# A change to a kernel

A Trainium2 kernel in raw Bass. Each change is traced through the code before it is run; then its result is given, and at the end why.

## The inputs

From the reference program:

~~~python
kernel_name = 'mk_cond_seq_d2_seqx_r2_47a4c6'
~~~

The reference program's inputs, by name, type and shape:

~~~text
x: float32 [8, 512, 512]
cond_2048: float32 [8, 1024]
mask_BxS_ik0: int32 [8, 512]
L0_cond_norm_scale: float32 [512]
L0_cond_norm_bias: float32 [512]
L0_cond_Wq: float32 [512, 512]
L0_cond_bq: float32 [512]
L0_cond_Wk: float32 [512, 512]
L0_cond_bk: float32 [512]
L0_cond_Wv: float32 [512, 512]
L0_cond_bv: float32 [512]
L0_cond_film_emb_W: float32 [1024, 1024]
L0_cond_film_emb_b: float32 [1024]
L0_cond_film_norm_scale: float32 [512]
L0_cond_film_norm_bias: float32 [512]
L0_cond_film_out_W: float32 [512, 512]
L0_cond_film_out_b: float32 [512]
L1_cond_ln1_g: float32 [512]
L1_cond_ln1_b: float32 [512]
L1_cond_Wqkv: float32 [512, 1536]
L1_cond_bqkv: float32 [1536]
L1_cond_Wproj: float32 [512, 512]
L1_cond_bproj: float32 [512]
L1_cond_W_ada: float32 [1024, 1536]
L1_cond_b_ada: float32 [1536]
L1_cond_W_in: float32 [512, 2048]
L1_cond_W_conv: float32 [1024, 1, 4]
L1_cond_b_conv: float32 [1024]
L1_cond_W_x: float32 [1024, 96]
L1_cond_W_dt: float32 [64, 1024]
L1_cond_b_dt: float32 [1024]
L1_cond_A_log: float32 [1024, 16]
L1_cond_D_param: float32 [1024]
L1_cond_W_out: float32 [1024, 512]
L1_cond_ln2_g: float32 [1024]
L1_cond_ln2_b: float32 [1024]
L1_cond_W_full: float32 [1024, 512]
L1_cond_b_full: float32 [512]
~~~

## The kernel

This version passes the check below. Parts that the changes do not touch are left out, as marked.

~~~python
from contextlib import ExitStack
import numpy as np
import concourse.bass as bass
from concourse import mybir
ALU = mybir.AluOpType
ACT = mybir.ActivationFunctionType
F32 = mybir.dt.float32
I32 = mybir.dt.int32
AX = mybir.AxisListType.X
P = 128
B, T, D, E = 8, 512, 512, 1024
TT, DC, EC = T // P, D // P, E // P
# ... lines 13 to 15 left out
IC = DI // P
# ... lines 17 to 21 left out
VECTORS = [
# ... lines 23 to 25 left out
    ("L1_cond_b_conv", 0, IC), ("L1_cond_b_dt", 0, IC), ("L1_cond_D_param", 0, IC),
# ... lines 27 to 45 left out
class Ring:
    def __init__(self, banks, full, emptied, order):
        self.banks, self.full, self.emptied = banks, full, emptied
# ... lines 49 to 56 left out
    def at(self, *key):
        return self.place[key] + 1
# ... lines 59 to 64 left out
def build(nc, a, out):
    ctx = ExitStack()
    with ctx:
# ... lines 68 to 76 left out
        space = ctx.enter_context(nc.psum_tensor("bank", [P, 8, 512], F32))
        bank = [space[:, i, :] for i in range(8)]
# ... lines 79 to 84 left out
        def col(name, c):
            return cols[:, COL[name] + c:COL[name] + c + 1]
        early = ctx.enter_context(ExitStack())
        w_l0, w_l1 = sb("w_l0", [P, 4 * DC * D]), sb("w_l1", [P, 4 * DC * D], c=early)
        W, at = {}, 0
        for name, place, n in [(k, w_l0, D) for k in ("L0_cond_Wk", "L0_cond_Wq", "L0_cond_Wv", "L0_cond_film_out_W")] + [
                ("L1_cond_Wqkv", w_l1, 3 * D), ("L1_cond_Wproj", w_l1, D)]:
            at = at if place is w_l0 or name.endswith("Wproj") else 0
            W[name] = place[:, at:at + DC * n].rearrange("p (c n) -> p c n", n=n)
            at += DC * n
        w_a, w_b = w_l0[:, 0:2 * DC * D], w_l0[:, 2 * DC * D:4 * DC * D]
        wide = {"xr": w_a.rearrange("p (c n) -> p c n", n=DI), "z": w_b.rearrange("p (c n) -> p c n", n=DI),
                "out": w_a.rearrange("p (c n) -> p c n", n=D), "full": w_b.rearrange("p (c n) -> p c n", n=D)}
        arrived = {name: sem("arrived_" + name) for name in list(W) + ["xr", "z", "out", "full"]}
# ... lines 99 to 101 left out
        def load_wide(eng, name):
            src = {"xr": a["L1_cond_W_in"][:, 0:DI], "z": a["L1_cond_W_in"][:, DI:2 * DI],
                   "out": a["L1_cond_W_out"], "full": a["L1_cond_W_full"]}[name]
            eng.dma_start(wide[name], src.rearrange("(c p) n -> p c n", p=P)).then_inc(arrived[name], 16)
        with early:
            X = sb("X", [P, TT, D], c=early)
            setup(nc, a, bank, ident, cols, bq8, aneg, convw, per_batch, gate_d, X, load, arrived)
            attend(nc, a, bank, ident, cols, col, bq8, per_batch, x1_d, xm_d, attn_d, X, W, load, load_wide, arrived)
        mix(nc, a, out, space, bank, ident, col, aneg, convw, x1_d, xm_d, attn_d, gate_d, b_d, wide, load_wide, arrived)
def setup(nc, a, bank, ident, cols, bq8, aneg, convw, per_batch, gate_d, X, load, arrived):
    ctx = ExitStack()
    with ctx:
# ... lines 114 to 138 left out
        with nc.Block() as block:
# ... lines 140 to 196 left out
            def _(dve):
# ... lines 198 to 219 left out
                for i, (g, bb, sc, sh, at_a, at_b) in enumerate((
# ... lines 221 to 223 left out
                    for at, v in ((at_a, g), (at_b, bb)):
                        for c in range(DC):
                            last = nc.vector.tensor_scalar(per_batch[:, :, at + c], scale1[:, i, c, :],
# ... lines 227 to 230 left out
def attend(nc, a, bank, ident, cols, col, bq8, per_batch, x1_d, xm_d, attn_d, X, W, load, load_wide, arrived):
    ctx = ExitStack()
    with ctx:
# ... lines 234 to 293 left out
        with nc.Block() as block:
# ... lines 295 to 342 left out
            def _(act):
# ... lines 344 to 347 left out
                def inv_std(n, i):
# ... lines 349 to 351 left out
                    nc.scalar.activation(rs[:], rt[:], ACT.Exp, scale=-0.5).then_inc(ln_r0, 1)
                def l0(n, g):
                    if S_TURN_X <= g < S_TURN_X + DC:
                        c = g - S_TURN_X
                        act.wait_ge(t1_full, n * T1 + T1_X + c + 1)
                        nc.scalar.activation(NT[:, c, :], turn_bank[c % 2][:], ACT.Identity, scale=col("L0_cond_norm_scale", c),
                                             bias=col("L0_cond_norm_bias", c)).then_inc(t1_done, 1)
# ... lines 359 to 363 left out
                    if S_E <= g < S_E + TT:
# ... lines 365 to 368 left out
                        nc.scalar.activation(H[:, t, :], turn_bank[t % 2][:], ACT.Identity,
                                             scale=cur[:, VALID + t:VALID + t + 1]).then_inc(t1_done, 1)
# ... lines 371 to 376 left out
                    if g == S_TURN_Y:
                        for c in range(DC):
                            act.wait_ge(t1_full, n * T1 + T1_Y + c + 1)
                            nc.scalar.activation(NT[:, c, :], turn_bank[c % 2][:], ACT.Silu, scale=cur[:, FILM_A + c:FILM_A + c + 1],
# ... lines 381 to 384 left out
                    if S_TURN_X1 <= g < S_TURN_X1 + DC // 2:
                        if g == S_TURN_X1:
                            act.wait_ge(xm_out, n * 16)
                        for c in range(2 * (g - S_TURN_X1), 2 * (g - S_TURN_X1) + 2):
                            act.wait_ge(t1_full, n * T1 + T1_X1 + c + 1)
                            nc.scalar.activation(XM[:, c, :], turn_bank[c % 2][:], ACT.Identity, scale=cur[:, LN1_A + c:LN1_A + c + 1],
                                                 bias=cur[:, LN1_B + c:LN1_B + c + 1]).then_inc(t1_done, 1)
                def l1(b, n):
                    act.preload_act_table_set(EXP_AND_LN)
                    for i in range(2 * DC):
# ... lines 395 to 397 left out
                        if i < DC:
                            nc.scalar.activation(Q2[:, i, :], qk_bank[i % 2][:], ACT.Identity, scale=DH1 ** -0.5,
                                                 bias=bq8[:, i:i + 1]).then_inc(t2_done, 1)
                        else:
                            nc.scalar.activation(K2[:, i - DC, :], qk_bank[i % 2][:], ACT.Identity,
                                                 bias=col("L1_cond_bqkv", i)).then_inc(t2_done, 1)
# ... lines 404 to 419 left out
                    for c in range(DC):
                        act.wait_ge(t2_full, b * T2 + T2_O + c + 1)
                        nc.scalar.activation(Q2[:, c, :], qk_bank[c % 2][:], ACT.Identity).then_inc(t2_done, 1)
# ... lines 423 to 429 left out
            def _(dve):
# ... lines 431 to 454 left out
                def l0(n, g):
# ... lines 456 to 458 left out
                    if S_K <= g < S_K + DC:
# ... lines 460 to 463 left out
                        nc.vector.scalar_tensor_tensor(out=KT[:, c, :], in0=m1_bank[c % 2][:], scalar=col("L0_cond_bk", c),
# ... lines 465 to 674 left out
                    for h in range(H1):
                        for k in range(TT):
                            if h + 1 < H1:
                                scores(h + 1, k)
                            pe.wait_ge(pexp, b * SC + (h + 1) * TT)
                            pe.wait_ge(pt_done, b * PTN + h * TT + k)
                            for t in range(TT):
                                last = nc.tensor.transpose(pt_bank[:, t * P:(t + 1) * P], PR[:, h % 2, t, k * P:(k + 1) * P], ident[:])
                            last.then_inc(pt_full, 1)
                            if n is not None:
                                l0(n, 1 + h * TT + k)
                        pe.wait_ge(pt_done, b * PTN + (h + 1) * TT)
                        pe.wait_ge(o_done, b * O + O_PV + h)
                        for t in range(TT):
                            for k in range(TT):
                                last = nc.tensor.matmul(o_bank[:, t * DH1:(t + 1) * DH1], PT[:, k, t * P:(t + 1) * P],
                                                        V2[:, k, h * DH1:(h + 1) * DH1], start=(k == 0), stop=(k == TT - 1))
                        last.then_inc(o_full, 1)
                    pe.wait_ge(o_done, b * O + O_PV + H1)
                    if n is not None:
                        pe.wait_ge(t1_done, (n + 1) * T1)
                    for c in range(DC):
                        pe.wait_ge(t2_done, b * T2 + T2_O + max(c - 1, 0))
                        turn(qk_bank[c % 2], H2, c).then_inc(t2_full, 1)
                    pe.wait_ge(t2_done, b * T2 + T2)
                    for t in range(TT):
                        pe.wait_ge(o_done, b * O + O_P + max(t - 1, 0))
                        product(vp_bank[t % 2], lambda k: Q2[:, k, t * P:(t + 1) * P], lambda k: wproj[:, k, :]).then_inc(o_full, 1)
                pe.wait_ge(blocks_done, P // DH0)
                for name in ("L0_cond_Wk", "L0_cond_Wq", "L0_cond_Wv", "L0_cond_film_out_W"):
                    pe.wait_ge(arrived[name], 16)
                l0_alone(l0, 0)
                for name in ("L1_cond_Wqkv", "L1_cond_Wproj"):
                    pe.wait_ge(arrived[name], 16)
                for b in range(B - 1):
                    l1(b, b + 1)
                l1(B - 1, None)
def mix(nc, a, out, space, bank, ident, col, aneg, convw, x1_d, xm_d, attn_d, gate_d, b_d, wide, load_wide, arrived):
    ctx = ExitStack()
    with ctx:
        def sem(name):
            return ctx.enter_context(nc.semaphore(name))
        def sb(name, shape, dt=F32):
            return ctx.enter_context(nc.sbuf_tensor(name, shape, dt))
        HC, UC = IC // 2, IC // 4
        UNITS, SLOTS, DEEP = 2 * N, 2 * N, 6
        TURNED, ADDED = (N + 1) * TT, (N - 1) * TT
        w_x = sb("w_x", [P, IC, XD])
        w_dt = sb("w_dt", [RANK, DI])
        bias_full = sb("bias_full", [P, D])
        gate = sb("gate", [P, D])
        XM = sb("XM2", [P, DC, T])
        U = sb("U", [P, IC, T])
        G = sb("G", [P, IC, T])
        ZS = sb("ZS", [P, 3, HC, T])
        delta = sb("delta", [P, IC, T])
        DU = sb("DU", [P, IC, T])
        brep = sb("brep", [P, 3, T])
        HS = sb("HS", [P, DEEP, UC, T])
        acc = sb("acc", [P, TT, HC * P])
        comb = sb("comb", [P, TT, 2 * D])
        e_abs = sb("e_abs", [P, HC, T])
        xdbl = sb("xdbl", [XD, T])
        C = sb("C", [P, 2, TT, N])
        stats = sb("stats2", [P, TT, 2, 6])
        mv, rs, rt, veps = sb("mv2", [P, TT, 2]), sb("rs2", [P, TT]), sb("rt2", [P, TT]), sb("veps2", [P, TT])
        nmr, minus1, spare = sb("nmr", [P, TT]), sb("minus1", [P, 1]), sb("spare2", [P, 1])
        small_in, bias_in, gate_in, xm_in = sem("small_in"), sem("b_full_in"), sem("gate_in"), sem("xm_in")
        attn_in, x1_in, out_done = ([sem(f"{k}{i}") for i in range(TT)] for k in ("attn_in", "x1_in", "out_done"))
        brep_in = [sem(f"brep_in{i}") for i in range(3)]
        b_out = sem("b_out")
        conv0, u_done = sem("conv0"), sem("u_done")
        sp_abs, sp_exp, sp_w, sp_w1, sp_ln = sem("sp_abs"), sem("sp_exp"), sem("sp_w"), sem("sp_w1"), sem("sp_ln")
        corr_w, corr_done, delta_done, du_done = sem("corr_w"), sem("corr_done"), sem("delta_done"), sem("du_done")
        zeroed, ud_done, z_done = sem("zeroed"), sem("ud_done"), sem("z_done")
        dA_done, scanned, dbu_done = sem("dA_done"), sem("scanned"), sem("dbu_done")
        yt_full, sum_begun, acc_done, tot_done, g_done = sem("yt_full"), sem("sum_begun"), sem("acc_done"), sem("tot_done"), sem("g_done")
        ln_var, ln_ln, ln_r0, ln_done, chat = sem("ln2_var"), sem("ln2_ln"), sem("ln2_r0"), sem("ln2_done"), sem("chat")
        silu_done, gate_done, out_ready = sem("silu2_done"), sem("gate_done"), sem("out_ready")
# ... lines 754 to 790 stand in the diff
            return ([((n, f"xr{PE_XR.get(s)}"), "dve")] * (s in PE_XR) + [((n, f"z{PE_Z.get(s)}"), "act")] * (s in PE_Z)
                    + [((n, "xd"), "dve")] * (PE_XD.get(s) == 0) + [((n, f"dt{PE_DT1.get(s)}"), "act")] * (s in PE_DT1)
                    + [((n, "C"), "dve")] * (s == PE_C))
        def tail_uses(p, s):
            return ([((p, f"o{t}"), "act") for t, k in [PE_O.get(s, (0, 1))] if k == 0]
                    + [((p, f"c{t}{'ab'[k]}"), "act") for t, k in [PE_CT.get(s, (0, 2))] if k < 2]
                    + [((p, f"f{t}"), "dve") for t, k in [PE_F.get(s, (0, 1))] if k == 0])
        def dt_uses(b, s):
            return [((b, f"dt{PE_DT0.get(s)}"), "act")] * (s in PE_DT0)
        order = [use for s in range(SLOTS) for use in front_uses(0, s)]
        for b in range(B):
            for s in range(SLOTS):
                order += (tail_uses(b - 1, s) if b else []) + dt_uses(b, s)
            for s in range(SLOTS):
                order += front_uses(b + 1, s) if b + 1 < B else []
        order += [use for s in range(SLOTS) for use in tail_uses(B - 1, s)]
        ring = Ring(bank[6:8], sem("ring_full"), {"act": sem("ring_act"), "dve": sem("ring_dve")}, order)
        def after(eng, s, value):
            if value > 0:
                eng.wait_ge(s, value)
        def place(u):
            return u // UNITS, u % UNITS // 2, u % 2
        def chunks(j, s):
            c = j % 2 * HC + s * UC
            return slice(c, c + UC)
        def zs(n, c):
            return ZS[:, (2 * n + c // HC) % 3, c % HC, :]
        def w1(n, c):
            return ZS[:, (2 * n + 1 + c // HC) % 3, c % HC, :]
        with nc.Block() as block:
            @block.sync
            def _(sp):
                def load_xm(n):
                    sp.dma_start(XM[:], xm_d[n]).then_inc(xm_in, 16)
                def store_b(n):
                    sp.wait_ge(*ring.done(n, "xd"))
                    sp.dma_start(b_d[n], xdbl[RANK:RANK + N, :]).then_inc(b_out, 16)
                def load_row(m):
                    b, n = m // (2 * N), m % N
                    if m >= 2 * N * B:
                        return
                    if m % (2 * N) == 0:
                        sp.wait_ge(b_out, (b + 1) * 16)
                    after(sp, dbu_done, 2 * (m - 2))
                    sp.dma_start(brep[:, m % 3, :], b_d[b, n:n + 1, :].to_broadcast([P, T])).then_inc(brep_in[m % 3], 16)
                def weights(name, *key):
                    sp.wait_ge(ring.full, ring.at(*key))
                    load_wide(sp, name)
                def load_attn(p, t):
                    after(sp, out_ready, (p - 1) * TT + t + 1)
                    sp.dma_start(comb[:, t, D:2 * D], attn_d[p, t * P:(t + 1) * P, :]).then_inc(attn_in[t], 16)
                def load_gate(p):
                    after(sp, out_ready, p * TT)
                    sp.dma_start(gate[:], gate_d[p:p + 1, :].to_broadcast([P, D])).then_inc(gate_in, 16)
                def front(n, s):
                    if s == SP_B:
                        store_b(n)
                def tail(p, s):
                    if s in SP_X1:
                        t = SP_X1[s]
                        sp.wait_ge(ring.full, ring.at(p, f"c{t}b"))
                        sp.dma_start(comb[:, t, D:2 * D], x1_d[p, t * P:(t + 1) * P, :]).then_inc(x1_in[t], 16)
                    if s in SP_STORE:
                        t = SP_STORE[s]
                        sp.wait_ge(out_ready, p * TT + t + 1)
                        sp.dma_start(out[p, t * P:(t + 1) * P, :], comb[:, t, 0:D]).then_inc(out_done[t], 16)
                def half0(b, p):
                    for s in range(SLOTS):
                        if s % 2 == 0:
                            load_row(b * 2 * N + s // 2 + 4)
                        if b and s == 0:
                            weights("full", b, "z7")
                        if b + 1 < B and s == SP_XM:
                            sp.wait_ge(ring.full, ring.at(b, "z7"))
                            load_xm(b + 1)
                        if p is not None:
                            tail(p, s)
                            if b + 1 < B and s == SP_XR:
                                weights("xr", p, "o3")
                def half1(b, n, p):
                    for s in range(SLOTS):
                        if s % 2 == 0:
                            load_row((b * 2 + 1) * N + s // 2 + 4)
                        if n is not None:
                            front(n, s)
                            if s == SP_OUT:
                                weights("out", n, "xr7")
                            if p is not None and s == SP_Z:
                                weights("z", p, "f3")
                        if p is not None:
                            tail(p, s + SLOTS)
                        if s == SP_GATE:
                            load_gate(b)
                        if s in SP_ATTN:
                            load_attn(b, SP_ATTN[s])
# ... lines 886 to 902 left out
            def _(pool):
# ... lines 904 to 924 left out
                def finish_delta(n, c):
# ... lines 926 to 931 left out
                    nc.gpsimd.tensor_tensor(DU[:, c, :], delta[:, c, :], U[:, c, :], ALU.mult).then_inc(du_done, 1)
                def front(n, s):
                    if s in POOL_CORR1:
                        correct(n, POOL_CORR1[s])
                    if s in POOL_DELTA1:
                        finish_delta(n, POOL_DELTA1[s])
                def tail(p, s):
                    if s in POOL_OUT:
                        t = POOL_OUT[s]
                        pool.wait_ge(gate_in, (p + 1) * 16)
                        pool.wait_ge(silu_done, p * TT + t + 1)
                        nc.gpsimd.tensor_tensor(comb[:, t, 0:D], comb[:, t, 0:D], gate[:], ALU.mult).then_inc(gate_done, 1)
                        pool.wait_ge(gate_done, p * TT + t + 1)
                        pool.wait_ge(x1_in[t], (p + 1) * 16)
                        nc.gpsimd.tensor_tensor(comb[:, t, 0:D], comb[:, t, 0:D], comb[:, t, D:2 * D], ALU.add).then_inc(out_ready, 1)
                def half0(b, p):
                    for s in range(SLOTS):
                        dbu(b * 2 * UNITS + s + 4)
                        if s in POOL_CORR0:
                            correct(b, POOL_CORR0[s])
                        if s in POOL_DELTA0:
                            finish_delta(b, POOL_DELTA0[s])
                        if p is not None:
                            tail(p, s)
                def half1(b, n, p):
                    for s in range(SLOTS):
                        if n is not None:
                            front(n, s)
                        dbu((b * 2 + 1) * UNITS + s + 4)
                        if p is not None:
                            tail(p, s + SLOTS)
                for s in range(SLOTS):
                    front(0, s)
                for u in range(4):
                    dbu(u)
                half0(0, None)
                for b in range(B - 1):
                    half1(b, b + 1, b - 1 if b else None)
                    half0(b + 1, b)
                half1(B - 1, None, B - 2)
                for s in range(LAST):
                    tail(B - 1, s)
            @block.scalar
            def _(act):
                def decay(u):
                    if u >= 2 * B * UNITS:
                        return
                    j, n, s = place(u)
                    if n == 0:
                        act.wait_ge(du_done, j * HC + s * UC + UC)
                    after(act, scanned, u - 1)
                    for i in range(UC):
                        c = j % 2 * HC + s * UC + i
                        last = nc.scalar.activation(dA[:, s, i, 1:T], delta[:, c, 1:T], ACT.Exp, scale=aneg[:, c, n:n + 1])
                    last.then_inc(dA_done, 1)
                def softplus(n, c):
                    i, half = n * IC + c, 2 * (n - 1) + c // HC
                    x, b_dt, e = ring.bank(n, f"dt{c}"), col("L1_cond_b_dt", c), e_abs[:, c % HC, :]
                    act.wait_ge(ring.full, ring.at(n, f"dt{c}"))
                    after(act, corr_done, i - HC + 1)
                    nc.scalar.activation(e, x[:], ACT.Abs, bias=b_dt).then_inc(sp_abs, 1)
                    after(act, dA_done, (half + 1) * UNITS)
                    nc.scalar.activation(delta[:, c, :], x[:], ACT.Relu, bias=b_dt).then_inc(ring.emptied["act"], 1)
                    act.wait_ge(sp_abs, i + 1)
                    nc.scalar.activation(e, e, ACT.Exp, scale=-1.0).then_inc(sp_exp, 1)
                    act.wait_ge(sp_exp, i + 1)
                    after(act, g_done, (2 * n + c // HC - 1) * HC)
                    nc.scalar.activation(w1(n, c), e, ACT.Identity, bias=1.0).then_inc(sp_w, 1)
                    act.wait_ge(sp_w, i + 1)
                    nc.scalar.activation(w1(n, c), w1(n, c), ACT.Identity, bias=minus1[:]).then_inc(sp_w1, 1)
                def log1p(n, pair):
                    act.preload_act_table_set(LN_NEAR_1)
                    for c in pair:
                        after(act, dbu_done, (2 * (n - 1) + c // HC + 1) * UNITS)
                        nc.scalar.activation(DU[:, c, :], e_abs[:, c % HC, :], ACT.Ln, bias=1.0).then_inc(sp_ln, 1)
                    act.preload_act_table_set(EXP_AND_LN)
                def set_sum(j):
                    b = j // 2
                    act.wait_ge(*ring.done(b, "C"))
                    for t in range(TT):
                        act.wait_ge(yt_full, j * TURNED + t + 1)
                        nc.scalar.activation(acc[:, t, :], y_bank[t % 2][:], ACT.Identity, scale=C[:, b % 2, t, 0:1]).then_inc(sum_begun, 1)
                def silu_z(n, pair):
                    for c in pair:
# ... lines 1016 to 1027 stand in the diff
                            nc.scalar.activation(U[:, c, :], U[:, c, :], ACT.Silu).then_inc(u_done, 1)
                        act.preload_act_table_set(EXP_AND_LN)
                    if s in ACT_CONV0:
                        c = ACT_CONV0[s]
                        act.wait_ge(ring.full, ring.at(n, f"xr{c}"))
                        after(act, du_done, (n - 1) * IC + c + 1)
                        if c < HC:
                            after(act, tot_done, (2 * n - 2) * HC + c + 1)
                        else:
                            after(act, ud_done, (n - 1) * HC + c - HC + 1)
                        nc.scalar.activation(U[:, c, :], ring.bank(n, f"xr{c}")[:], ACT.Identity, scale=convw[:, c, TAPS - 1:TAPS],
                                             bias=col("L1_cond_b_conv", c)).then_inc(conv0, 1)
                    if s in ACT_Z:
                        c = ACT_Z[s]
                        act.wait_ge(ring.full, ring.at(n, f"z{c}"))
                        after(act, g_done, (2 * n + c // HC - 2) * HC)
                        if c >= HC:
                            act.wait_ge(corr_done, n * IC + c - HC + 1)
                        nc.scalar.activation(zs(n, c), ring.bank(n, f"z{c}")[:], ACT.Identity).then_inc(ring.emptied["act"], 1)
                    if s in ACT_A1:
# ... lines 1048 to 1055 stand in the diff
                        act.wait_ge(ring.full, ring.at(p, f"o{t}"))
                        after(act, out_done[t], p * 16)
                        nc.scalar.activation(comb[:, t, 0:D], ring.bank(p, f"o{t}")[:], ACT.Identity).then_inc(ring.emptied["act"], 1)
                    if s in ACT_LN:
                        t = ACT_LN[s]
                        act.wait_ge(ln_var, p * TT + t + 1)
                        nc.scalar.activation(rt[:, t:t + 1], veps[:, t:t + 1], ACT.Ln).then_inc(ln_ln, 1)
                        act.wait_ge(ln_ln, p * TT + t + 1)
                        nc.scalar.activation(rs[:, t:t + 1], rt[:, t:t + 1], ACT.Exp, scale=-0.5).then_inc(ln_r0, 1)
                    if s in ACT_NORM:
                        t = ACT_NORM[s]
                        act.wait_ge(ln_done, p * TT + t + 1)
                        nc.scalar.activation(comb[:, t, :], comb[:, t, :], ACT.Identity, scale=rs[:, t:t + 1], bias=nmr[:, t:t + 1]).then_inc(chat, 1)
                    if s in ACT_CT:
                        t, k = ACT_CT[s]
                        use = f"c{t}{'ab'[k]}"
                        act.wait_ge(ring.full, ring.at(p, use))
                        for i in range(DC):
                            c = k * DC + i
                            last = nc.scalar.activation(G[:, c, t * P:(t + 1) * P], ring.bank(p, use)[:, i * P:(i + 1) * P], ACT.Identity,
                                                        scale=col("L1_cond_ln2_g", c), bias=col("L1_cond_ln2_b", c))
                        last.then_inc(ring.emptied["act"], 1)
                    if s in ACT_OUT:
                        for t in ACT_OUT[s]:
                            act.wait_ge(*ring.done(p, f"f{t}"))
                            nc.scalar.activation(comb[:, t, 0:D], comb[:, t, 0:D], ACT.Silu).then_inc(silu_done, 1)
                        act.preload_act_table_set(EXP_AND_LN)
                def half0(b, p):
                    for s in range(SLOTS):
                        decay(b * 2 * UNITS + s + 2)
                        if s == 1:
                            set_sum(b * 2)
                        if p is not None:
                            tail(p, s)
                        if s in ACT_A0:
# ... lines 1091 to 1098 stand in the diff
                        if s == 1:
# ... lines 1100 to 1109 stand in the diff
                    front(0, s)
                for u in range(2):
                    decay(u)
                half0(0, None)
                for b in range(B - 1):
                    half1(b, b + 1, b - 1 if b else None)
                    half0(b + 1, b)
                half1(B - 1, None, B - 2)
                for s in range(LAST):
                    tail(B - 1, s)
            @block.vector
            def _(dve):
                link_front, link_tail = Link(dve, own_front, IC * (TAPS - 2)), Link(dve, own_tail, 5 * TT)
                def scan(u):
                    if u >= 2 * B * UNITS:
                        return
                    dve.wait_ge(dA_done, u + 1)
                    dve.wait_ge(dbu_done, u + 1)
                    h = HS[:, u % DEEP].rearrange("p i t -> p (i t)")
                    nc.vector.tensor_tensor_scan(h, dA[:, u % 2].rearrange("p i t -> p (i t)"), h, 0.0, ALU.mult, ALU.add).then_inc(scanned, 1)
                def add(j, n, pair):
                    for t in pair:
                        dve.wait_ge(yt_full, j * TURNED + n * TT + t + 1)
                        nc.vector.scalar_tensor_tensor(out=acc[:, t, :], in0=y_bank[t % 2][:], scalar=C[:, j // 2 % 2, t, n:n + 1], in1=acc[:, t, :],
                                                       op0=ALU.mult, op1=ALU.add).then_inc(acc_done, 1)
                def total(j, pair):
                    b, q = j // 2, j % 2
                    for i in pair:
                        c, y = q * HC + i, y_bank[i % 2][:]
                        dve.wait_ge(yt_full, j * TURNED + N * TT + i + 1)
                        if q == 0:
                            nc.vector.scalar_tensor_tensor(out=y, in0=U[:, c, :], scalar=col("L1_cond_D_param", c), in1=y,
                                                           op0=ALU.mult, op1=ALU.add).then_inc(tot_done, 1)
                        else:
                            dve.wait_ge(ud_done, b * HC + i + 1)
                            nc.vector.tensor_tensor(y, y, G[:, c, :], ALU.add).then_inc(tot_done, 1)
                    for i in pair:
                        c = q * HC + i
                        if q == 0 and b:
                            dve.wait_ge(ring.full, ring.at(b - 1, "f3"))
                        dve.wait_ge(z_done, b * IC + c + 1)
                        dve.wait_ge(tot_done, j * HC + i + 1)
                        nc.vector.tensor_tensor(G[:, c, :], y_bank[i % 2][:], zs(b, c), ALU.mult).then_inc(g_done, 1)
                def front(n, s):
                    if s == 0:
                        link_front.begin(n)
                    if s in DVE_CONV:
                        c = DVE_CONV[s]
                        dve.wait_ge(ring.full, ring.at(n, f"xr{c}"))
                        dve.wait_ge(conv0, n * IC + c + 1)
                        for k in range(TAPS - 1):
                            lag = TAPS - 1 - k
                            y = U[:, c, lag:T]
                            last = nc.vector.scalar_tensor_tensor(out=y, in0=ring.bank(n, f"xr{c}")[:, 0:T - lag], scalar=convw[:, c, k:k + 1],
                                                                  in1=y, op0=ALU.mult, op1=ALU.add)
                            if k < TAPS - 2:
                                link_front(last)
                        last.then_inc(ring.emptied["dve"], 1)
                    if s == DVE_XD:
                        dve.wait_ge(ring.full, ring.at(n, "xd"))
                        after(dve, b_out, n * 16)
                        nc.vector.tensor_copy(xdbl[:], ring.bank(n, "xd")[0:XD, :]).then_inc(ring.emptied["dve"], 1)
                    if s == DVE_C:
                        dve.wait_ge(ring.full, ring.at(n, "C"))
                        nc.vector.tensor_copy(C[:, n % 2], ring.bank(n, "C")[:, 0:TT * XD].rearrange("p (t x) -> p t x", x=XD)[:, :, RANK + N:XD]).then_inc(
                            ring.emptied["dve"], 1)
                def tail(p, s):
                    if s == 0:
                        link_tail.begin(p)
                    if s in DVE_STATS:
                        t = DVE_STATS[s]
                        dve.wait_ge(attn_in[t], (p + 1) * 16)
                        nc.vector.bn_stats(stats[:, t, 1, :], comb[:, t, D:2 * D])
                        dve.wait_ge(*ring.done(p, f"o{t}"))
                        link_tail(nc.vector.bn_stats(stats[:, t, 0, :], comb[:, t, 0:D]))
                        nc.vector.memset(spare[:], 0.0)
                        link_tail(nc.vector.bn_aggr(mv[:, t, :], stats[:, t].rearrange("p s k -> p (s k)")))
                        nc.vector.tensor_scalar(veps[:, t:t + 1], mv[:, t, 1:2], EPS, None, ALU.add).then_inc(ln_var, 1)
                    if s in DVE_NEWTON:
                        t = DVE_NEWTON[s]
# ... lines 1190 to 1195 left out
                    if s in DVE_F:
                        t = DVE_F[s]
                        dve.wait_ge(ring.full, ring.at(p, f"f{t}"))
# ... lines 1199 to 1211 left out
                def half1(b, n, p):
                    for s in range(SLOTS):
# ... lines 1214 to 1216 left out
                        if n is not None:
                            front(n, s)
# ... lines 1219 to 1223 left out
                for s in range(SLOTS):
                    front(0, s)
# ... lines 1226 to 1237 left out
            def _(pe):
# ... lines 1239 to 1242 left out
                def y_free(j, k):
                    if k < 2:
                        after(pe, g_done, (j - 1) * HC + 3 + k)
                    elif k < TT + 2:
# ... lines 1247 to 1265 left out
                def front(n, s):
                    if s in PE_XR:
                        c = PE_XR[s]
                        if c == 0:
                            pe.wait_ge(xm_in, (n + 1) * 16)
                            pe.wait_ge(arrived["xr"], max(n, 1) * 16)
                        ring.wait_free(pe, n, f"xr{c}")
                        product(ring.bank(n, f"xr{c}")[:], lambda k: wide["xr"][:, k, c * P:(c + 1) * P], lambda k: XM[:, k, :],
                                range(DC), DC).then_inc(ring.full, 1)
                    if s in PE_Z:
                        c = PE_Z[s]
                        if c == 0:
                            pe.wait_ge(arrived["z"], max(n, 1) * 16)
                        ring.wait_free(pe, n, f"z{c}")
                        product(ring.bank(n, f"z{c}")[:], lambda k: wide["z"][:, k, c * P:(c + 1) * P], lambda k: XM[:, k, :],
                                range(DC), DC).then_inc(ring.full, 1)
                    if s in PE_XD:
                        k = PE_XD[s]
                        pe.wait_ge(u_done, n * IC + (k + 1) * HC)
                        if k == 0:
                            ring.wait_free(pe, n, "xd")
                        last = product(ring.bank(n, "xd")[0:XD, :], lambda c: w_x[:, c, :], lambda c: U[:, c, :],
                                       range(k * HC, (k + 1) * HC), IC)
                        if k == 1:
                            last.then_inc(ring.full, 1)
                    if s in PE_DT1:
                        dt(n, PE_DT1[s])
                    if s == PE_C:
                        ring.wait_free(pe, n, "C")
                        for t in range(TT):
                            last = nc.tensor.transpose(ring.bank(n, "C")[:, t * XD:(t + 1) * XD], xdbl[:, t * P:(t + 1) * P], ident[0:XD, 0:XD])
                        last.then_inc(ring.full, 1)
                def dt(n, c):
# ... lines 1299 to 1301 left out
                    nc.tensor.matmul(ring.bank(n, f"dt{c}")[:], w_dt[:, c * P:(c + 1) * P], xdbl[0:RANK, :], start=True, stop=True).then_inc(ring.full, 1)
                def tail(p, s):
                    if s in PE_O:
                        t, k = PE_O[s]
# ... lines 1306 to 1310 left out
                        last = product(ring.bank(p, f"o{t}")[:], lambda c: G[:, c, t * P:(t + 1) * P], lambda c: wide["out"][:, c, :],
                                       range(k * HC, (k + 1) * HC), IC)
                        if k == 1:
                            last.then_inc(ring.full, 1)
                    if s in PE_CT:
                        t, k = PE_CT[s]
# ... lines 1317 to 1322 left out
                        last.then_inc(ring.full, 1)
                    if s in PE_F:
                        t, k = PE_F[s]
                        if k == 0:
                            if t == 0:
                                pe.wait_ge(arrived["full"], min(p + 1, B - 1) * 16)
                            ring.wait_free(pe, p, f"f{t}")
                        pe.wait_ge(*ring.done(p, f"c{t}{'ab'[k]}"))
                        last = product(ring.bank(p, f"f{t}")[:], lambda c: G[:, c, t * P:(t + 1) * P], lambda c: wide["full"][:, c, :],
                                       range(k * HC, (k + 1) * HC), IC)
                        if k == 1:
                            last.then_inc(ring.full, 1)
# ... lines 1335 to 1342 left out
                def half0(b, p):
                    for s in range(SLOTS):
# ... lines 1345 to 1347 left out
                        if s in PE_DT0:
                            dt(b, PE_DT0[s])
                def half1(b, n):
                    if n is not None:
                        front(n, 0)
                    for s in range(SLOTS):
                        step(b * 2 + 1, s)
                        if n is not None and s:
                            front(n, s)
                pe.wait_ge(small_in, 2 * 16)
                for s in range(SLOTS):
                    front(0, s)
# ... lines 1360 to 1386 left out
~~~

## The check

Each version is built for the chip and then run in the instruction-level simulator with its race detector on. The run must end, and the outputs must be finite and agree with the reference within bounds. A version can fail by a data race, a semaphore race, a deadlock, NaN or inf, wrong values, a read of memory that it has not written, or a refusal by the build. The simulator fills memory that was never written with NaN and refuses most reads of bytes that still belong to an earlier tile.

## Change 1, to the kernel above

~~~diff
--- before.py
+++ after.py
@@ -754,37 +754,37 @@
         own_front, own_tail = sem("front_dve"), sem("tail_dve")
         dA = space[:, 0:4, :].rearrange("p (s i) t -> p s i t", s=2)
         y_bank = bank[4:6]
-        PE_XR = {0: 0, 1: 1, 3: 2, 4: 3, 6: 4, 7: 5, 9: 6, 10: 7}
-        PE_Z = {12: 0, 13: 1, 16: 2, 22: 3, 23: 4, 25: 5, 26: 6, 28: 7}
-        PE_XD = {14: 0, 15: 1}
-        PE_DT1, PE_C = {17: 0, 18: 1, 20: 2, 21: 3}, 19
-        PE_DT0 = {4: 4, 5: 5, 9: 6, 12: 7}
-        PE_O = {2: (0, 0), 3: (0, 1), 7: (1, 0), 8: (1, 1), 13: (2, 0), 14: (2, 1), 19: (3, 0), 20: (3, 1)}
-        PE_CT = {10: (0, 0), 11: (0, 1), 17: (1, 0), 18: (1, 1), 23: (2, 0), 24: (2, 1), 28: (3, 0), 29: (3, 1)}
-        PE_F = {15: (0, 0), 16: (0, 1), 21: (1, 0), 22: (1, 1), 26: (2, 0), 27: (2, 1), 30: (3, 0), 31: (3, 1)}
-        ACT_CONV0 = {2: 0, 3: 1, 5: 2, 6: 3, 8: 4, 9: 5, 11: 6, 12: 7}
-        ACT_UD = {4: (4, 5), 7: (6, 7)}
-        ACT_SILU_U = {9: (0, 1, 2, 3), 14: (4, 5, 6, 7)}
-        ACT_Z = {15: 0, 16: 1, 19: 2, 25: 3, 26: 4, 28: 5, 29: 6, 31: 7}
-        ACT_A1, ACT_LN1 = {20: 0, 21: 1, 23: 2, 24: 3}, {22: (0, 1), 25: (2, 3)}
-        ACT_A0, ACT_LN0 = {7: 4, 8: 5, 12: 6, 15: 7}, {9: (4, 5), 16: (6, 7)}
-        ACT_SILU_Z1, ACT_SILU_Z0 = {27: (0, 1), 30: (2, 3)}, {29: (4, 5), 30: (6, 7)}
-        ACT_O = {6: 0, 11: 1, 17: 2, 23: 3}
-        ACT_LN = {8: 0, 13: 1, 19: 2, 25: 3}
-        ACT_NORM = {10: 0, 15: 1, 21: 2, 27: 3}
-        ACT_CT = {13: (0, 0), 14: (0, 1), 20: (1, 0), 21: (1, 1), 26: (2, 0), 27: (2, 1), 31: (3, 0), 32: (3, 1)}
-        ACT_OUT = {22: (0,), 28: (1,), 36: (2, 3)}
-        DVE_CONV = {1: 0, 2: 1, 4: 2, 5: 3, 7: 4, 8: 5, 10: 6, 11: 7}
-        DVE_XD, DVE_C = 16, 20
-        DVE_STATS = {6: 0, 11: 1, 17: 2, 23: 3}
-        DVE_NEWTON = {8: 0, 13: 1, 19: 2, 25: 3}
-        DVE_F = {17: 0, 23: 1, 28: 2, 33: 3}
-        POOL_CORR1, POOL_DELTA1 = {22: 0, 24: 1, 26: 2, 28: 3}, {23: 0, 25: 1, 27: 2, 28: 3}
-        POOL_CORR0, POOL_DELTA0 = {10: 4, 12: 5, 17: 6, 19: 7}, {11: 4, 13: 5, 18: 6, 20: 7}
-        POOL_OUT = {23: 0, 29: 1, 37: 2, 38: 3}
-        SP_B, SP_OUT, SP_ATTN, SP_GATE, SP_XM = 18, 13, {10: 0, 12: 1, 14: 2, 16: 3}, 8, 1
-        SP_X1 = {13: 0, 20: 1, 26: 2, 31: 3}
-        SP_STORE = {25: 0, 31: 1, 39: 2, 40: 3}
+        PE_XR = {0: 0, 1: 1, 2: 2, 4: 3, 5: 4, 6: 5, 8: 6, 9: 7}
+        PE_Z = {10: 0, 11: 1, 14: 2, 20: 3, 22: 4, 23: 5, 25: 6, 26: 7}
+        PE_XD = {12: 0, 13: 1}
+        PE_DT1, PE_C = {15: 0, 16: 1, 18: 2, 19: 3}, 17
+        PE_DT0 = {3: 4, 4: 5, 7: 6, 9: 7}
+        PE_O = {1: (0, 0), 2: (0, 1), 5: (1, 0), 6: (1, 1), 14: (2, 0), 15: (2, 1), 20: (3, 0), 21: (3, 1)}
+        PE_CT = {10: (0, 0), 11: (0, 1), 16: (1, 0), 17: (1, 1), 22: (2, 0), 23: (2, 1), 27: (3, 0), 28: (3, 1)}
+        PE_F = {12: (0, 0), 13: (0, 1), 18: (1, 0), 19: (1, 1), 24: (2, 0), 25: (2, 1), 29: (3, 0), 30: (3, 1)}
+        ACT_CONV0 = {2: 0, 3: 1, 4: 2, 6: 3, 7: 4, 8: 5, 10: 6, 11: 7}
+        ACT_UD = {6: (4, 5), 7: (6, 7)}
+        ACT_SILU_U = {9: (0, 1, 2, 3), 13: (4, 5, 6, 7)}
+        ACT_Z = {12: 0, 14: 1, 16: 2, 23: 3, 25: 4, 26: 5, 28: 6, 29: 7}
+        ACT_A1, ACT_LN1 = {17: 0, 18: 1, 21: 2, 22: 3}, {20: (0, 1), 24: (2, 3)}
+        ACT_A0, ACT_LN0 = {6: 4, 7: 5, 10: 6, 11: 7}, {8: (4, 5), 14: (6, 7)}
+        ACT_SILU_Z = {3: (0, 1, 2, 3), 16: (4, 5, 6, 7)}
+        ACT_O = {5: 0, 9: 1, 18: 2, 24: 3}
+        ACT_LN = {7: 0, 11: 1, 20: 2, 26: 3}
+        ACT_NORM = {9: 0, 13: 1, 22: 2, 27: 3}
+        ACT_CT = {12: (0, 0), 13: (0, 1), 18: (1, 0), 19: (1, 1), 24: (2, 0), 25: (2, 1), 29: (3, 0), 30: (3, 1)}
+        ACT_OUT = {36: (0, 1, 2, 3)}
+        DVE_CONV = {1: 0, 2: 1, 3: 2, 5: 3, 6: 4, 7: 5, 9: 6, 10: 7}
+        DVE_XD, DVE_C = 14, 18
+        DVE_STATS = {4: 0, 8: 1, 17: 2, 23: 3}
+        DVE_NEWTON = {6: 0, 10: 1, 19: 2, 25: 3}
+        DVE_F = {14: 0, 20: 1, 26: 2, 31: 3}
+        POOL_CORR1, POOL_DELTA1 = {20: 0, 22: 1, 24: 2, 26: 3}, {21: 0, 23: 1, 25: 2, 27: 3}
+        POOL_CORR0, POOL_DELTA0 = {9: 4, 11: 5, 15: 6, 17: 7}, {10: 4, 12: 5, 16: 6, 18: 7}
+        POOL_OUT = {37: 0, 38: 1, 39: 2, 40: 3}
+        SP_B, SP_OUT, SP_ATTN, SP_GATE, SP_XM = 16, 13, {11: 0, 12: 1, 14: 2, 16: 3}, 10, 1
+        SP_X1 = {13: 0, 19: 1, 25: 2, 30: 3}
+        SP_STORE = {38: 0, 39: 1, 40: 2, 41: 3}
         SP_XR, SP_Z = 24, 2
         LAST = max(SP_STORE) + 1
         def front_uses(n, s):
@@ -1016,12 +1016,13 @@
                         act.wait_ge(*ring.done(n, f"z{c}"))
                         nc.scalar.activation(zs(n, c), zs(n, c), ACT.Silu).then_inc(z_done, 1)
                     act.preload_act_table_set(EXP_AND_LN)
+                def skip(b, s):
+                    if s in ACT_UD:
+                        for c in ACT_UD[s]:
+                            if b:
+                                act.wait_ge(ring.full, ring.at(b - 1, "f3"))
+                            nc.scalar.activation(G[:, c, :], U[:, c, :], ACT.Identity, scale=col("L1_cond_D_param", c)).then_inc(ud_done, 1)
                 def front(n, s):
-                    if s in ACT_UD and n:
-                        for c in ACT_UD[s]:
-                            if n >= 2:
-                                act.wait_ge(ring.full, ring.at(n - 2, "f3"))
-                            nc.scalar.activation(G[:, c, :], U[:, c, :], ACT.Identity, scale=col("L1_cond_D_param", c)).then_inc(ud_done, 1)
                     if s in ACT_SILU_U:
                         for c in ACT_SILU_U[s]:
                             act.wait_ge(*ring.done(n, f"xr{c}"))
@@ -1048,8 +1049,6 @@
                         softplus(n, ACT_A1[s])
                     if s in ACT_LN1:
                         log1p(n, ACT_LN1[s])
-                    if s in ACT_SILU_Z1:
-                        silu_z(n, ACT_SILU_Z1[s])
                 def tail(p, s):
                     if s in ACT_O:
                         t = ACT_O[s]
@@ -1091,8 +1090,8 @@
                             softplus(b, ACT_A0[s])
                         if s in ACT_LN0:
                             log1p(b, ACT_LN0[s])
-                        if s in ACT_SILU_Z0:
-                            silu_z(b, ACT_SILU_Z0[s])
+                        if s in ACT_SILU_Z:
+                            silu_z(b, ACT_SILU_Z[s])
                 def half1(b, n, p):
                     for s in range(SLOTS):
                         decay((b * 2 + 1) * UNITS + s + 2)
@@ -1100,10 +1099,9 @@
                             set_sum(b * 2 + 1)
                         if p is not None:
                             tail(p, s + SLOTS)
+                        skip(b, s)
                         if n is not None:
                             front(n, s)
-                        elif s in ACT_UD:
-                            front(b + 1, s)
                 act.preload_act_table_set(EXP_AND_LN)
                 act.wait_ge(zeroed, 3)
                 for s in range(SLOTS):
~~~

### Trace

1. The diff, hunk by hunk.
   - Hunk 1: slot tables for PE, ACT, DVE, Pool and SP. They place uses of the two ring banks 6 and 7, and accesses to U, G, ZS, comb, xdbl, C and e_abs. `ACT_SILU_Z1` and `ACT_SILU_Z0` become `ACT_SILU_Z = {3: (0..3), 16: (4..7)}`. `ACT_OUT` becomes one group at 36.
   - Hunk 2: the `ACT_UD` code leaves `front(n)` and becomes `skip(b, s)`. It reads U, writes G and increments `ud_done`.
   - Hunk 3: `silu_z` leaves `front`.
   - Hunk 4: `half0` runs `silu_z(b, ACT_SILU_Z[s])`.
   - Hunk 5: `half1` calls `skip(b, s)` before `front(n, s)`, and the `elif` goes.

2. Sizes. The tables treat a half as 32 slots, so SLOTS = UNITS = 32, N = 16, IC = 8, HC = 4, UC = 2. No buffer shape changes and no operand changes its memory.

3. Does `skip` keep its guard? The old call had n = b+1 and waited for f3 of n-2 = b-1 when n >= 2. The new one waits for f3 of b-1 when b >= 1. These are equal. U chunks 4 and 5 are read at slot 6, and 6 and 7 at slot 7. `conv0` overwrites chunk 4 at slot 7, 5 at 8, 6 at 10 and 7 at 11, each waiting `ud_done >= (n-1)*HC + c-HC+1`. At slot 7 `skip` stands before `front`, so the wait has its producer ahead of it on ACT. The last block still runs it. Closed, for b = 0, a middle b and 7.

4. Does `silu_z` run late enough and early enough? `z7` is copied at slot 29 of `front(n)`, before `half0(n)`, and `ring.done(n, z)` is waited on. `z_done` still rises in the order 0..7 per block. `total(2b)` needs the complete accumulation of half 2b, so the first four at slot 3 precede it. `total(2b+1)` needs 8, given at slot 16 of the earlier half. No inversion.

5. ZS rotation. zs(n, h0) uses index 2n, zs(n, h1) and w1(n, h0) use 2n+1, and w1(n, h1) uses 2n+2, all mod 3.
   - z0 moves to slot 12. The last holder of 2n is w1(n-1, h1), read by the Pool correction. `conv0` of chunk 7 at slot 11 has already waited `du_done >= n*8`. The body of `correct` is left out, but `finish_delta` for chunk 7 follows it in the tables.
   - z4..z7 at 25, 26, 28, 29 wait `corr_done` for chunks 0..3, at Pool 20, 22, 24, 26, with `log1p` at 20 and 24. Satisfiable.
   - w1 waits on `g_done` for the z half that it overwrites. Ordered.

6. Does each engine empty the ring in ring order?
   - half0 ring: o0 1, dt4 3, dt5 4, o1 5, dt6 7, dt7 9, c0a 10, c0b 11, f0 12, o2 14, c1a 16, c1b 17, f1 18, o3 20, c2a 22, c2b 23, f2 24, c3a 27, c3b 28, f3 29.
   - ACT empties: o0 5, dt4 6, dt5 7, o1 9, dt6 10, dt7 11, c0a 12, c0b 13, o2 then c1a 18, c1b 19, o3 then c2a 24, c2b 25, c3a 29, c3b 30. Inside a slot `ACT_O` precedes `ACT_CT`, so the order matches.
   - half1 ring: xr0 0, xr1 1, xr2 2, xr3 4, xr4 5, xr5 6, xr6 8, xr7 9, z0 10, z1 11, xd 12, z2 14, dt0 15, dt1 16, C 17, dt2 18, dt3 19, z3 20, z4 22, z5 23, z6 25, z7 26.
   - ACT: z0 12, z1 14, z2 16, dt0 17, dt1 18, dt2 21, dt3 22, z3 23, z4 25 and on. DVE: the convs, XD 14, C 18. The orders match.

7. Can the two-bank ring stall? Each use needs the use two places back.
   - half0: dt5 (PE 4) needs o0 (ACT 5); o1 (PE 5) needs dt4 (ACT 6); c1b (17) needs o2 (18); c2b (23) needs o3 (24).
   - half1: z3 (20) needs dt2 (21).
   - PE thus leans at most one ACT slot ahead. The old tables had that too: dt5 at PE 5 against o0 at ACT 6. The rest are at zero or less: f0 12 against c0a 12, and the second part of xd at PE 13 against the silu at ACT 13.

8. DVE against ACT. `DVE_STATS` 4 waits for o0, copied at ACT 5, where before both stood at 6. ACT slot 5 begins with `decay` of unit 7, which waits until units 0..5 are scanned. Would scan 5 stand behind the blocked stats? The scan call is left out. However, `DVE_CONV` at slot s already waited for `conv0` at ACT slot s+1 in the old half1, and `scan` has an end guard, so it runs at least one unit ahead. Newton 6/10/19/25 against ACT_LN 7/11/20/26 has the same one-slot lead. The call's position in half0 is unseen.

9. Early PE slots. xr2 moves from PE 3 to PE 2 and needs xr0 emptied at DVE 1, which needs `conv0` at ACT 2, behind `set_sum` at ACT 1. `set_sum` needs the four n=0 turns of this half. They must be issued by PE step 2, where step 3 sufficed before. `step` is left out. `set_sum` at slot 1 suggests turns by then, but no printed line proves it. The o0 products at PE 1 and 2, one slot earlier, depend on `g_done` through unseen lines too. These remain open liveness risks.

10. Tail data. c{t} transposes are at 10, 16, 22, 27, with norms at ACT 9, 13, 22, 27. CT writes G block t only after c{t} is full, which on PE follows o{t}; the Trainium skill's tensor-engine page states that matmuls complete in program order. x1 loads wait for c{t}b. f3 ends at PE 30, DVE 31, ACT silu 36, Pool 37..40, stores 38..41, each behind its semaphore. Gate load at SP 10 waits `out_ready`, given at Pool slot 8 of half1. Attn loads at 11..16 wait `out_ready` per t.

11. Delta and dbu. `finish_delta` of 3 is at Pool 27, and `dbu` of the next half starts at 28. In half0 chunk 7 is at 18, before 28. `decay` of the next half waits `du_done` at ACT 30 and 31. xdbl is rewritten at DVE 14 after the xd product, behind the earlier dt matmuls on PE, and waits `b_out`. SP stores B at 16.

12. Weighing. Every moved access keeps a semaphore wait, so a race or wrong values looks unlikely. The remaining risk is a deadlock from step 9 or step 8. The riskiest new access is the U overwrite by `conv0` behind `skip`, closed by the `ud_done` wait. The forecast is a pass, with deadlock as the alternative.

Verdict before the run: it passes the check (chance of passing: 80 in 100).

### Result

The version passed the check.

## Why change 1 passed

A near version failed with a data race:

~~~text
PsumBankConflict: PSUM bank conflict (core 0): PE WRITE(bank) and the earlier Activation READ(bank) both use PSUM bank 6, partitions 0-31, and nothing orders them: the earlier instruction is Activation instruction #642 and engine PE is only synchronized with Activation instructions through #640.
Prior Instruction I-13608 : ACT Activation out=[dt.float32@delta_set+1536:[[4096, 128], [1, 512]]] in=[dt.float32@bank_set+3072:[[4096, 128], [1, 512]], dt.float32@cols_set+47:[[76, 128], [1, 1]], 1, 0] func=ActivationFunctionType.Relu  update:S[ring_act]++1
[cut]
~~~

From that version to this one (the hunks that bear on the fault; one other is left out):

~~~diff
--- before.py
+++ after.py
@@ -755,19 +755,19 @@
         dA = space[:, 0:4, :].rearrange("p (s i) t -> p s i t", s=2)
         y_bank = bank[4:6]
-        PE_XR = {0: 0, 1: 1, 3: 2, 4: 3, 6: 4, 7: 5, 9: 6, 10: 7}
-        PE_Z = {12: 0, 13: 1, 16: 2, 22: 3, 24: 4, 25: 5, 27: 6, 28: 7}
-        PE_XD = {14: 0, 15: 1}
-        PE_DT1, PE_C = {17: 0, 18: 1, 20: 2, 21: 3}, 19
+        PE_XR = {0: 0, 1: 1, 2: 2, 4: 3, 5: 4, 6: 5, 8: 6, 9: 7}
+        PE_Z = {10: 0, 11: 1, 14: 2, 20: 3, 22: 4, 23: 5, 25: 6, 26: 7}
+        PE_XD = {12: 0, 13: 1}
+        PE_DT1, PE_C = {15: 0, 16: 1, 18: 2, 19: 3}, 17
         PE_DT0 = {3: 4, 4: 5, 7: 6, 9: 7}
         PE_O = {1: (0, 0), 2: (0, 1), 5: (1, 0), 6: (1, 1), 14: (2, 0), 15: (2, 1), 20: (3, 0), 21: (3, 1)}
         PE_CT = {10: (0, 0), 11: (0, 1), 16: (1, 0), 17: (1, 1), 22: (2, 0), 23: (2, 1), 27: (3, 0), 28: (3, 1)}
         PE_F = {12: (0, 0), 13: (0, 1), 18: (1, 0), 19: (1, 1), 24: (2, 0), 25: (2, 1), 29: (3, 0), 30: (3, 1)}
-        ACT_CONV0 = {2: 0, 3: 1, 5: 2, 6: 3, 8: 4, 9: 5, 11: 6, 12: 7}
+        ACT_CONV0 = {2: 0, 3: 1, 4: 2, 6: 3, 7: 4, 8: 5, 10: 6, 11: 7}
         ACT_UD = {6: (4, 5), 7: (6, 7)}
-        ACT_SILU_U = {10: (0, 1, 2, 3), 14: (4, 5, 6, 7)}
-        ACT_Z = {15: 0, 16: 1, 18: 2, 25: 3, 27: 4, 28: 5, 30: 6, 31: 7}
-        ACT_A1, ACT_LN1 = {19: 0, 20: 1, 23: 2, 25: 3}, {22: (0, 1), 26: (2, 3)}
+        ACT_SILU_U = {9: (0, 1, 2, 3), 13: (4, 5, 6, 7)}
+        ACT_Z = {12: 0, 14: 1, 16: 2, 23: 3, 25: 4, 26: 5, 28: 6, 29: 7}
+        ACT_A1, ACT_LN1 = {17: 0, 18: 1, 21: 2, 22: 3}, {20: (0, 1), 24: (2, 3)}
         ACT_A0, ACT_LN0 = {6: 4, 7: 5, 10: 6, 11: 7}, {8: (4, 5), 14: (6, 7)}
-        ACT_SILU_Z = {2: (0, 1, 2, 3), 4: (4, 5, 6, 7)}
+        ACT_SILU_Z = {3: (0, 1, 2, 3), 16: (4, 5, 6, 7)}
         ACT_O = {5: 0, 9: 1, 18: 2, 24: 3}
         ACT_LN = {7: 0, 11: 1, 20: 2, 26: 3}
~~~

The place most easily broken is the release order of ring banks 6 and 7. `order` fixes the uses, and ACT reports each release with a bare increment of `ring.emptied["act"]`, so a count identifies a use only if ACT empties in ring order.

In the near version ring order was dt3 (PE 21), z3 (22), z4 (24). But `ACT_Z` and `ACT_A1` both held chunk 3 at slot 25, and `front` tests `if s in ACT_Z` before `softplus(n, ACT_A1[s])`. z3 therefore gave the increment counted for dt3. The message fits: the pending read is the Relu into delta+1536, chunk 3, from bank+3072, bank 6. dt3 is use 16 of block 0's front, hence bank 6, and z4 is use 18, the same bank. PE was synchronized only through #640, likely z3's copy; the writer is likely z4, since the message does not name it and `wait_free` is left out.

This version has `ACT_A1` 22: 3 and `ACT_Z` 23: 3, so dt3 is released first. The first kernel had 24 and 25. The rule comes from the code; the message shows the resulting conflict. The Trainium skill's PSUM page says a TensorE write and a ScalarE read on one bank and quadrant at once raise an error on trn2; that was not run on a chip.

The trace in hindsight. The forecast was right. Step 6 decided it: it lists ACT's releases as "dt2 21, dt3 22, z3 23" against the ring's dt2, dt3, z3, which is the order the near version broke. It did not say that `ACT_Z` is tested before `ACT_A1` within a slot, though here no slot holds both.

No listed number proved false on recount. Step 12 is weak: "Every moved access keeps a semaphore wait" holds for the near version too as far as printed, since the hunk shown changes slot tables alone, and it names the U overwrite as riskiest when the ring order was.

Steps 5, 8 and 9 lean on left-out bodies (`correct`, the scan call, `step`); the pass settles the doubts of 8 and 9 about a stall for the simulator only.

To carry over. When slot tables move uses of a shared bank ring whose releases are bare counts per engine, list each engine's releases in program order, including the order of the `if` tests inside one slot, and compare them with the ring's order.
